# A change to a kernel

A Trainium2 kernel in Tile for eight cores. Each change is traced through the code before it is run; then its result is given, and at the end why.

## The inputs

From the reference program:

~~~python
kernel_name = 'mk_adj_resnorm_d4_adj_r2_b09a2d'
~~~

The reference program's inputs, by name, type and shape, before any split over the cores:

~~~text
x: bfloat16 [1354, 128]
adj: bfloat16 [1354, 1354]
L0_gnn_Wq: bfloat16 [1024, 128]
L0_gnn_Wk: bfloat16 [1024, 128]
L0_gnn_Wv: bfloat16 [1024, 128]
L0_gnn_Wo: bfloat16 [128, 1024]
L1_gnn_W: bfloat16 [128, 128]
L1_gnn_b: bfloat16 [128]
L2_gnn_kernel: bfloat16 [128, 128]
L2_gnn_bias: bfloat16 [128]
L3_gnn_v_node_feats: bfloat16 [4096, 128]
L3_gnn_uv_W1: bfloat16 [128, 128]
L3_gnn_uv_b1: bfloat16 [128]
L3_gnn_uv_W2: bfloat16 [128, 128]
L3_gnn_uv_b2: bfloat16 [128]
L3_gnn_uv_W3: bfloat16 [128, 128]
L3_gnn_uv_b3: bfloat16 [128]
L3_gnn_vu_W1: bfloat16 [128, 128]
L3_gnn_vu_b1: bfloat16 [128]
L3_gnn_vu_W2: bfloat16 [128, 128]
L3_gnn_vu_b2: bfloat16 [128]
L3_gnn_vu_W3: bfloat16 [128, 128]
L3_gnn_vu_b3: bfloat16 [128]
~~~

## The kernel

This version passes the check below.

~~~python
from contextlib import ExitStack, nullcontext
import math
import numpy as np
import ml_dtypes
import concourse.bass as bass
from concourse import mybir
from concourse.kernels.custom_comms import mesh
BF = mybir.dt.bfloat16
F32 = mybir.dt.float32
ACT = mybir.ActivationFunctionType
ALU = mybir.AluOpType
N, D, H, C = 1354, 128, 16, 8
L = 170
MP = 124
T = 11
GROUPS = [list(range(8))]
LIMIT = 76.0
SCALE = 128 ** -0.5
def input_shard_spec():
    return {}
def _consts():
    cb = np.zeros((128, 320), np.float32)
    cb[:, :128] = np.eye(128)
    cb[:, 128:256] = 1.0 / 128
    for p in range(128):
        for t in range(T):
            cb[p, 256 + t] = 1.0 if 11 * p + t < N else 0.0
        for i in range(16):
            cb[p, 272 + i] = 0.0 if (i % 2 == 1 and p >= 84 and (i // 2) % 4 < 3) else 1.0
        for v in range(4):
            cb[p, 288 + v] = 1.0 if (p // 8) % 4 == v else 0.0
        for r in range(8):
            cb[p, 304 + 2 * r] = 1.0 if r % 4 > 0 else 0.0
            cb[p, 305 + 2 * r] = 1.0 if r % 4 < 3 else 0.0
    cf = np.eye(128, dtype=np.float32) - 1.0 / 128
    return cb.astype(ml_dtypes.bfloat16), cf
def kernel(tc, ins, outs):
    nc = tc.nc
    out = outs[0]
    x, adj = ins["x"], ins["adj"]
    pid = nc.sync.partition_id()
    off = nc.sync.snap((pid * 677) // 4)
    base = nc.sync.snap((pid % 4) * 32)
    base_s = nc.scalar.snap((nc.scalar.partition_id() % 4) * 32)
    pid_v = nc.vector.partition_id()
    cb_np, cf_np = _consts()
    cbd = nc.inline_tensor(cb_np, name="cb")
    cfd = nc.inline_tensor(cf_np, name="cf")
    NCH = L * 128
    YS = (NCH + 16) * 8
    ybuf = nc.dram_tensor("ybuf", [3 * YS], BF)
    obuf = nc.dram_tensor("obuf", [(96 + NCH + 128) * 8], BF)
    def dr(t, offset, ap):
        return bass.AP(t, offset, ap)
    def sub(ap, offset, dims):
        return bass.AP(ap.tensor, ap.offset + offset, [ap.ap[0]] + dims)
    with (
        tc.sbuf_pool(name="const", bufs=1) as cp,
        tc.sbuf_pool(name="big", bufs=1) as big,
        ExitStack() as pe_order,
    ):
        cb = cp.tile([128, 320], BF, name="cb")
        cf = cp.tile([128, 128], F32, name="cf")
        ident = cb[:, 0:128]
        onesm = cb[:, 128:256]
        x2 = cp.tile([85, 2, 128], BF, name="x2")
        ar = cp.tile([85, 2, 1364], BF, name="ar")
        xT = cp.tile([128, L], BF, name="xT")
        wq = [cp.tile([128, 8, 128], BF, name=f"w{i}") for i in range(3)]
        wo = cp.tile([128, 1024], BF, name="wo")
        adjm = cp.tile([85, 16, L], BF, name="adjm")
        cbf = cp.tile([128, 64], F32, name="cbf")
        woT = cp.tile([128, 8, 128], BF, name="woT")
        dum = cp.tile([128, 1], F32, name="dum")
        zpad = cp.tile([16, 64], BF, name="zpad")
        warm = cp.tile([128, 128], BF, name="warm")
        ET = big.tile([128, 8, T, L], BF, name="ET")
        kT = [big.tile([128, T, MP], BF, name=f"kT{v}") for v in range(4)]
        kU = big.tile([128, T, MP], BF, name="kU")
        qT = big.tile([128, T * MP], BF, name="qT")
        Vx = big.tile([128, H, T, 32], BF, name="Vx")
        nc.vector.memset(zpad[:], 0.0)
        nc.gpsimd.dma_start(out=wq[2][:], in_=ins["L0_gnn_Wv"][:, :].rearrange("(p b) k -> p b k", b=8))
        nc.scalar.dma_start(out=cb[:], in_=cbd[:, :])
        nc.sync.dma_start(out=x2[:], in_=x[bass.ds(off, L), :].rearrange("(p s) d -> p s d", s=2))
        nc.sync.dma_start(out=ar[:, :, :N], in_=adj[bass.ds(off, L), :].rearrange("(p s) m -> p s m", s=2))
        nc.scalar.dma_start(out=wq[1][:], in_=ins["L0_gnn_Wk"][:, :].rearrange("(p b) k -> p b k", b=8))
        nc.scalar.dma_start(out=wq[0][:], in_=ins["L0_gnn_Wq"][:, :].rearrange("(p b) k -> p b k", b=8))
        nc.vector.memset(warm[:], 0.0)
        nc.vector.memset(ar[:, :, N:], 0.0)
        nc.gpsimd.memset(Vx[:].rearrange("p h t c -> p (h t c)").bitcast(F32), 0.0)
        nc.vector.tensor_copy(cbf[:], cb[:, 256:320])
        pe_order.enter_context(tc.manual_schedule(engines={mybir.EngineType.PE}))
        with (
            tc.psum_pool(name="psS", bufs=2) as psS,
            tc.psum_pool(name="psA", bufs=2) as psA,
        ):
            with tc.sbuf_pool(name="pro", bufs=1) as pro:
                pw = psA.tile([128, 512], F32, name="A")
                for _ in range(36):
                    nc.tensor.matmul(pw[:, :128], warm[:], warm[:], start=True, stop=True)
                nc.gpsimd.dma_start(out=dr(ybuf, NCH * 8, [[YS, 3], [64, 2], [1, 64]]), in_=zpad[:6])
                wT = [pro.tile([128, 1024], BF, name=f"wT{i}") for i in range(3)]
                def wtrans(i):
                    for h_, pool, nm, cpy in ((0, psS, "S", nc.vector.tensor_copy), (1, psA, "A", nc.scalar.copy)):
                        pt = pool.tile([128, 4, 128], BF, name=nm)
                        for b in range(4):
                            nc.tensor.transpose(pt[:, b, :], wq[i][:, 4 * h_ + b, :], ident)
                        cpy(wT[i][:].rearrange("k (j b) -> k b j", b=8)[:, 4 * h_:4 * h_ + 4], pt[:])
                def proj(i, q):
                    Y = (big if i == 2 else pro).tile([85, 2, 1024], BF, name=f"Y{i}")
                    for s_ in range(2):
                        for hlf in range(2):
                            ps = psA.tile([128, 512], F32, name="A")
                            nc.tensor.matmul(ps[:85, :], xT[:, 85 * s_:85 * s_ + 85], wT[i][:, 512 * hlf:512 * hlf + 512], start=True, stop=True)
                            (nc.scalar.copy if hlf else nc.vector.tensor_copy)(Y[:, s_, 512 * hlf:512 * hlf + 512], ps[:85, :])
                    q.dma_start(out=dr(ybuf, i * YS, [[1024, 85], [85 * 1024, 2], [1, 1024]]), in_=Y[:])
                def chunks(i, q, b_):
                    c_ = big.tile([MP, H, 88], BF, name=f"cc{i}")
                    q.dma_start(out=c_[:], in_=dr(ybuf, b_ * 8 + i * YS, [[88, MP], [N * 8, H], [1, 88]]))
                    return c_
                pt = psA.tile([128, 2, 128], BF, name="A")
                for s_ in range(2):
                    nc.tensor.transpose(pt[:, s_, :85], x2[:, s_, :], ident[:85, :85])
                nc.vector.tensor_copy(xT[:].rearrange("k (p s) -> k s p", s=2), pt[:, :, :85])
                wtrans(1)
                wtrans(0)
                proj(1, nc.sync)
                proj(0, nc.sync)
                kc = chunks(1, nc.sync, base)
                qc = chunks(0, nc.sync, base)
                wtrans(2)
                proj(2, nc.sync)
                vc = chunks(2, nc.sync, base)
                def flip(c_, dst):
                    c2 = pro.tile([MP, T, H, 8], BF, name="c2", bufs=2)
                    cv = c_[:].rearrange("p h (t c) -> p t h c", c=8)
                    for t0, nt, cpy in ((0, 6, nc.vector.tensor_copy), (6, 5, nc.scalar.copy)):
                        nc.vector.tensor_copy(c2[:, t0:t0 + nt], cv[:, t0:t0 + nt])
                        p_ = psA.tile([128, 6, 128], BF, name="A")
                        for j in range(nt):
                            nc.tensor.transpose(p_[:, j, :MP], c2[:, t0 + j].rearrange("p h c -> p (h c)"), ident[:MP, :MP])
                        cpy(dst[:, t0:t0 + nt], p_[:, :nt, :MP])
                Em = big.tile([128, T, L], BF, name="Em")
                def expo(t0, nt):
                    pt = psS.tile([128, 12, 2, 128], BF, name="S")
                    for t in range(t0, t0 + nt):
                        for s_ in range(2):
                            nc.tensor.transpose(pt[:MP, t, s_, :85], ar[:, s_, t::T][:, :MP], ident[:85, :85])
                    nc.scalar.activation(
                        Em[:MP, t0:t0 + nt, :].rearrange("p t (l s) -> p t l s", s=2),
                        pt[:MP, t0:t0 + nt, :, :85].rearrange("p t s l -> p t l s"), ACT.Exp, scale=2.0)
                expo(0, 6)
                flip(kc, kU)
                expo(6, 5)
                nc.vector.tensor_scalar(kT[0][:], kU[:], cbf[:, 32:33], None, ALU.mult)
                flip(qc, qT[:].rearrange("c (p t) -> c t p", t=T))
                lock = pro.tile([1, 8], BF, name="lock")
                landed = nc.gpsimd.tensor_copy(lock[:], qc[0:1, 0, 0:8])
                issue_q = tc.issue_after(landed.ins)
                with issue_q:
                  mesh.tile_mesh_allgather_device(
                      tc, ET[:MP].rearrange("p r t l -> p r (t l)"), Em[:MP].rearrange("p t l -> p (t l)"),
                      "R p f -> S p R f", replica_groups=GROUPS)
                for v in range(1, 4):
                    nc.vector.tensor_scalar(kT[v][:], kU[:], cbf[:, 32 + v:33 + v], None, ALU.mult)
                for g in range(4):
                    nc.vector.tensor_tensor(
                        Vx[:MP, g::4, :, 0:8],
                        vc[:, g::4, :].rearrange("p h (t c) -> p h t c", c=8),
                        cbf[:MP, :T].unsqueeze(1).unsqueeze(3).to_broadcast([MP, 4, T, 8]), ALU.mult)
                    nc.vector.tensor_copy(
                        Vx[:MP, g::4, :, 8], cbf[:MP, :T].unsqueeze(1).to_broadcast([MP, 4, T]))
            stat = big.tile([128, 4], BF, name="stat")
            safe = big.tile([1, 1], mybir.dt.int32, name="safe")
            gp = big
            Wall = cp.tile([128, 8, 128], BF, name="Wall")
            brow = cp.tile([1, 8, 128], BF, name="brow")
            onesr = cp.tile([1, L], BF, name="onesr")
            gate = kT[3][:, 0, 0:8]
            nc.gpsimd.tensor_copy(Wall[:, :, 0], gate)
            nc.gpsimd.tensor_copy(brow[:, :, 0], gate[0:1, :])
            nc.gpsimd.tensor_copy(wo[:, 0:8], gate)
            nc.gpsimd.tensor_copy(cf[:, 0:8], gate)
            nc.gpsimd.memset(onesr[:], 1.0)
            nc.sync.dma_start(out=wo[:], in_=ins["L0_gnn_Wo"][:, :])
            nc.sync.dma_start(out=cf[:], in_=cfd[:, :])
            wnames = ["L1_gnn_W", "L2_gnn_kernel"] + [f"L3_gnn_{d}_W{i}" for d in ("uv", "vu") for i in (1, 2, 3)]
            bnames = ["L1_gnn_b", "L2_gnn_bias"] + [f"L3_gnn_{d}_b{i}" for d in ("uv", "vu") for i in (1, 2, 3)]
            W = {}
            for i, nm in enumerate(wnames):
                W[nm] = Wall[:, i, :]
                nc.sync.dma_start(out=Wall[:, i, :], in_=ins[nm][:, :])
            for i, nm in enumerate(bnames):
                nc.sync.dma_start(out=brow[:, i, :], in_=ins[nm][:].unsqueeze(0))
            nc.sync.dma_start(out=dr(obuf, 0, [[48, 16], [1, 48]]), in_=zpad[:, :48])
            nc.sync.dma_start(out=dr(obuf, (96 + H * N) * 8, [[64, 16], [1, 64]]), in_=zpad[:, :64])
            epsc = cp.tile([128, 1], F32, name="epsc")
            halfW = cp.tile([128, 128], BF, name="halfW")
            nc.gpsimd.memset(epsc[:], 1e-5)
            nc.gpsimd.tensor_scalar(halfW[:], W["L1_gnn_W"], 0.5, None, ALU.mult)
            with tc.sbuf_pool(name="att", bufs=4) as att, nullcontext():
                pend = []
                step = [0]
                bg = []
                bg_ok = [0]
                def prep_w():
                    hold = []
                    for b0 in range(0, 8, 2):
                        def tr(b0=b0):
                            if not hold:
                                hold.append(psA.tile([128, 8, 128], BF, name="A"))
                            for b in (b0, b0 + 1):
                                nc.tensor.transpose(hold[0][:, b, :], wo[:, 128 * b:128 * b + 128], ident)
                            if b0 == 6:
                                nc.vector.tensor_copy(woT[:], hold[0][:])
                        bg.append(tr)
                def prep_adj(i0):
                    hold = []
                    for i in range(i0, i0 + 4):
                        def tr(i=i):
                            if not hold:
                                hold.append(psA.tile([85, 4, 2, 128], BF, name="A"))
                            pt = hold[0]
                            o = (677 * (i // 2)) // 4 + 85 * (i % 2)
                            for s_ in range(2):
                                nc.tensor.transpose(pt[:, i - i0, s_, :85], ar[:, s_, o:o + 85], ident[:85, :85])
                            if i == i0 + 3:
                                nc.vector.tensor_tensor(
                                    adjm[:, i0:i0 + 4, :].rearrange("p t (l s) -> p t s l", s=2), pt[:, :, :, :85],
                                    cbf[:85, 16 + i0:20 + i0].unsqueeze(2).unsqueeze(3).to_broadcast([85, 4, 2, 85]), ALU.mult)
                        bg.append(tr)
                def later(d, f):
                    pend.append((step[0] + d, f))
                def tick():
                    step[0] += 1
                    due = [e for e in pend if e[0] <= step[0]]
                    pend[:] = [e for e in pend if e[0] > step[0]]
                    for _, f in due:
                        f()
                    bg_ok[0] += 1
                    if bg and 15 <= bg_ok[0] <= 40 and step[0] > 45:
                        bg.pop(0)()
                def stats(after):
                    nc.gpsimd.memset(stat[:], 0.0)
                    for j, c_ in ((0, qc), (1, kc)):
                        n2 = big.tile([MP, H * T, 8], BF, name="n2")
                        nc.gpsimd.tensor_copy(n2[0:80, 0:8, 0], after[:, 0, 0, :])
                        cv = c_[:].rearrange("p h (t c) -> p (h t) c", c=8)
                        nc.gpsimd.tensor_tensor(n2[:], cv, cv, ALU.mult)
                        for w_ in (4, 2, 1):
                            nc.gpsimd.tensor_tensor(n2[:, :, :w_], n2[:, :, :w_], n2[:, :, w_:2 * w_], ALU.add)
                        nc.vector.reduce_max(stat[:MP, j:j + 1], n2[:, :, 0], mybir.AxisListType.X)
                    amx = big.tile([85, 4], F32, name="amx")
                    nc.vector.tensor_copy(amx[0:80, 0:4], after[:, 0, 0, 0:4])
                    for j in range(4):
                        nc.vector.tensor_reduce(
                            amx[:, j:j + 1], ar[:, j // 2, 682 * (j % 2):682 * (j % 2) + 682], mybir.AxisListType.X, ALU.max,
                            apply_absolute_value=True)
                    nc.vector.reduce_max(stat[:85, 2:3], amx[:], mybir.AxisListType.X)
                    stg = big.tile([128, 8, 4], BF, name="stg")
                    mesh.tile_mesh_allgather_device(tc, stg[:], stat[:], "R p f -> S p R f", replica_groups=GROUPS)
                    stm = big.tile([128, 4], BF, name="stm")
                    nc.vector.reduce_max(stm[:], stg[:].rearrange("p r j -> p j r"), mybir.AxisListType.X)
                    later(40, lambda: bound(stm))
                def bound(stm):
                    ps = psA.tile([1, 3, 128], F32, name="A")
                    for j in range(3):
                        nc.tensor.matmul(ps[:, j, :], stm[:, j:j + 1], ident, start=True, stop=True)
                    b_ = gp.tile([1, 8], F32, name="b_")
                    nc.vector.reduce_max(b_[:, 0:3], ps[:], mybir.AxisListType.X)
                    nc.vector.tensor_tensor(b_[:, 3:4], b_[:, 0:1], b_[:, 1:2], ALU.mult)
                    nc.vector.tensor_scalar(b_[:, 4:5], b_[:, 2:3], -2.0, LIMIT, ALU.mult, ALU.add)
                    nc.vector.tensor_tensor(b_[:, 5:6], b_[:, 4:5], b_[:, 4:5], ALU.mult)
                    nc.vector.scalar_tensor_tensor(b_[:, 6:7], b_[:, 3:4], SCALE * SCALE, b_[:, 5:6], ALU.mult, ALU.is_le)
                    nc.vector.tensor_scalar(b_[:, 4:5], b_[:, 4:5], 0.0, None, ALU.is_ge)
                    nc.vector.tensor_tensor(safe[:], b_[:, 6:7], b_[:, 4:5], ALU.mult)
                prep_w()
                for i0 in range(0, 16, 4):
                    prep_adj(i0)
                for g in range(4):
                    if g == 1:
                        later(20, lambda Og=Og: stats(Og))
                    bg_ok[0] = 0
                    OT = att.tile([128, 1360], BF, name="OT", bufs=2)
                    nc.gpsimd.memset(OT[:, N:], 1.0)
                    for R0, Rs, nR in ((0, 1, 3), (4, 1, 3), (3, 4, 2)):
                        w = L * nR
                        rsl = slice(R0, R0 + Rs * (nR - 1) + 1, Rs)
                        rstep = 169 if Rs == 1 else 677
                        accs = []
                        units = [(t, hh) for t in range(T) for hh in range(4)]
                        for c0 in range(0, 44, 3):
                            us = units[c0:c0 + 3]
                            nu = len(us)
                            S = psS.tile([128, 3, 512], F32, name="S")
                            for j, (t, hh) in enumerate(us):
                                qq = qT[32 * hh:32 * hh + 32, :]
                                nc.tensor.matmul(
                                    S[:MP, j, :w], kT[g][32 * hh:32 * hh + 32, t, :],
                                    sub(qq, (677 * R0) // 4, [[rstep, nR], [1, L]]), start=True, stop=True)
                            P = att.tile([MP, 3, w], BF, name="P", bufs=12)
                            P2 = att.tile([MP, 3, w], BF, name="P2", bufs=7)
                            nc.scalar.activation(P[:, :nu, :], S[:MP, :nu, :w], ACT.Exp, scale=SCALE)
                            for jj, (t, hh) in enumerate(us):
                                nc.vector.tensor_tensor(
                                    P2[:, jj, :].rearrange("p (r l) -> p r l", l=L),
                                    P[:, jj, :].rearrange("p (r l) -> p r l", l=L),
                                    ET[:MP, rsl, t, :], ALU.mult)
                            def pv(us=us, P2=P2, accs=accs, w=w, g=g):
                                if not accs:
                                    accs.append(psA.tile([128, 512], F32, name="A"))
                                acc = accs[0]
                                for j, (t, hh) in enumerate(us):
                                    nc.tensor.matmul(
                                        acc[32 * hh:32 * hh + 32, :w], Vx[:MP, 4 * hh + g, t, :], P2[:, j, :],
                                        start=(t == 0), stop=(t == T - 1))
                            n_ = step[0]
                            later(max(4, math.ceil(7.5 + 0.76 * n_) - n_), pv)
                            tick()
                        def ev(accs=accs, OT=OT, w=w, R0=R0, nR=nR, Rs=Rs):
                            acc = accs[0]
                            lw = 169 if Rs == 1 else L
                            nc.vector.tensor_copy(
                                sub(OT[:], (677 * R0) // 4, [[169 if Rs == 1 else 677, nR], [1, lw]]),
                                acc[:, :w].rearrange("c (r l) -> c r l", l=L)[:, :, :lw])
                        later(3 if step[0] > 20 else 7, ev)
                    Og = att.tile([80, 4, 17, 8], BF, name="Og", bufs=2)
                    rec = att.tile([80, 17, 4], F32, name="rec", bufs=2)
                    for k_, (t0, nt) in enumerate(((0, 6), (6, 6), (12, 5))):
                        hold = []
                        for j0 in range(0, nt, 2):
                            def flipO(OT=OT, t0=t0, js=range(j0, min(j0 + 2, nt)), hold=hold):
                                if not hold:
                                    hold.append(psA.tile([80, 6, 4, 32], BF, name="A"))
                                for j in js:
                                    nc.tensor.transpose(
                                        hold[0][:, j].rearrange("p a b -> p (a b)"),
                                        OT[:].rearrange("c (p t) -> c t p", t=17)[:, t0 + j, :], ident)
                            later(4 + (k_ * 3 + j0 // 2) * (g < 3), flipO)
                        def fin(t0=t0, nt=nt, Og=Og, rec=rec, g=g, hold=hold):
                            pm = hold[0]
                            nc.vector.reciprocal(rec[:, t0:t0 + nt, :], pm[:, :nt, :, 8])
                            nc.vector.tensor_tensor(
                                Og[:, :, t0:t0 + nt, :].rearrange("p h t c -> p t h c"), pm[:, :nt, :, 0:8],
                                rec[:, t0:t0 + nt, :].unsqueeze(3).to_broadcast([80, nt, 4, 8]), ALU.mult)
                        later(4 + (k_ * 3 + 2) * (g < 3), fin)
                    def st_(g=g, Og=Og):
                        for q, p0, np_, nt in ((0, 0, 40, 17), (1, 40, 39, 17), (0, 79, 1, 11)):
                            (nc.sync, nc.scalar if g == 3 else nc.sync)[q].dma_start(
                                out=dr(obuf, (96 + g * N + 17 * p0) * 8, [[136, np_], [4 * N * 8, 4], [1, 8 * nt]]),
                                in_=Og[p0:p0 + np_, :, 0:nt].rearrange("p h t c -> p h (t c)"))
                    later(14 if g < 3 else 5, st_)
                for _ in range(12):
                    tick()
        ok = nc.values_load(safe[0:1, 0:1], min_val=0, max_val=1, skip_runtime_bounds_check_because="a product of two comparison results, 0 or 1")
        with tc.If(ok == 0):
            with (
                tc.sbuf_pool(name="slow", bufs=1) as sl,
                tc.psum_pool(name="slp", bufs=1) as sp,
                tc.For_i(0, H, 1) as h,
            ):
                hT = []
                for c_ in (kc, qc):
                    p_ = sp.tile([8, 12, 128], BF, name="f")
                    for t in range(T):
                        nc.tensor.transpose(p_[:, t, :MP], c_[:, bass.ds(h, 1), 8 * t:8 * t + 8].rearrange("p o c -> p (o c)"), ident[:MP, :MP])
                    d_ = sl.tile([8, T * MP], BF, name=f"h{len(hT)}")
                    nc.vector.tensor_copy(d_[:].rearrange("c (p t) -> c t p", t=T), p_[:, :T, :MP])
                    hT.append(d_)
                vh = sl.tile([MP, T, 32], BF, name="vh")
                nc.vector.tensor_copy(vh[:], Vx[:MP, bass.ds(h, 1), :, :].rearrange("p o t c -> p (o t) c"))
                with tc.For_i(0, T, 1) as i:
                    ad = sl.tile([MP, T * MP], BF, name="ad")
                    nc.vector.memset(ad[:, N:], -1e30)
                    nc.sync.dma_start(out=ad[:, :N], in_=adj[bass.ds(i * 123, MP), :])
                    nc.vector.tensor_scalar(ad[:], ad[:], 2.0, None, ALU.mult)
                    qn = sl.tile([8, MP], BF, name="qn")
                    nc.vector.tensor_copy(qn[:], hT[1][:, bass.ds(i * 123, MP)])
                    S = sp.tile([128, 3, 512], F32, name="S")
                    kv = hT[0][:].rearrange("c (p t) -> c t p", t=T)
                    E = sl.tile([MP, T, MP], F32, name="E")
                    for b in range(3):
                        nt = min(4, T - 4 * b)
                        o_ = S[:MP, b, :MP * nt].rearrange("n (t p) -> n t p", p=MP)
                        nc.tensor.matmul(o_, qn[:], kv[:, 4 * b:4 * b + nt, :], start=True, stop=True)
                        nc.vector.scalar_tensor_tensor(
                            E[:, 4 * b:4 * b + nt, :], o_, SCALE,
                            ad[:].rearrange("n (p t) -> n t p", t=T)[:, 4 * b:4 * b + nt, :], ALU.mult, ALU.add)
                    mx = sl.tile([MP, 1], F32, name="mx")
                    nc.vector.tensor_reduce(mx[:], E[:], mybir.AxisListType.XY, ALU.max, negate=True)
                    Pb = sl.tile([MP, T, MP], BF, name="Pb")
                    nc.scalar.activation(Pb[:], E[:], ACT.Exp, bias=mx[:])
                    p_ = sp.tile([128, 12, 128], BF, name="t")
                    for t in range(T):
                        nc.tensor.transpose(p_[:MP, t, :MP], Pb[:, t, :], ident[:MP, :MP])
                    PT = sl.tile([MP, T, MP], BF, name="PT")
                    nc.vector.tensor_copy(PT[:], p_[:MP, :T, :MP])
                    O = sp.tile([128, 32], F32, name="O")
                    for t in range(T):
                        nc.tensor.matmul(O[:MP], PT[:, t, :], vh[:, t, :], start=(t == 0), stop=(t == T - 1))
                    nc.vector.reciprocal(mx[:], O[:MP, 8:9])
                    ob = sl.tile([MP, 8], BF, name="ob")
                    nc.vector.tensor_scalar(ob[:], O[:MP, 0:8], mx[:], None, ALU.mult)
                    nc.sync.dma_start(out=obuf[bass.ds((i * 123 + h * N + 96) * 8, MP * 8)].rearrange("(p c) -> p c", c=8), in_=ob[:])
        with (
            tc.sbuf_pool(name="tail", bufs=2) as tl,
            tc.psum_pool(name="psN", bufs=1) as psN,
            tc.psum_pool(name="psT", bufs=3) as psT,
        ):
            def dmy(n):
                pw = psN.tile([128, 128], F32, name="D")
                for _ in range(n):
                    nc.tensor.matmul(pw[:], warm[:], warm[:], start=True, stop=True)
            nc.scalar.activation(dum[:], epsc[:], ACT.Sqrt)
            Or0 = tl.tile([128, 1024], BF, name="Or0")
            Or1 = tl.tile([42, 1024], BF, name="Or1")
            nc.sync.dma_start(out=Or0[:], in_=dr(obuf, 768 - base * 8, [[1024, 128], [1, 1024]]))
            nc.scalar.dma_start(out=Or1[:], in_=dr(obuf, 768 - base_s * 8 + 128 * 1024, [[1024, 42], [1, 1024]]))
            OTr = tl.tile([128, 8, L], BF, name="OTr")
            dmy(44)
            for q_ in range(2):
                pt = psN.tile([128, 4, 256], BF, name=f"N{q_}")
                for j in range(4):
                    jb = 4 * q_ + j
                    nc.tensor.transpose(pt[:, j, 0:128], Or0[:, 128 * jb:128 * jb + 128], ident)
                    nc.tensor.transpose(pt[:, j, 128:170], Or1[:, 128 * jb:128 * jb + 128], ident[:42, :42])
                (nc.scalar.copy if q_ else nc.vector.tensor_copy)(OTr[:, 4 * q_:4 * q_ + 4], pt[:, :, :L])
            py = psT.tile([128, 176], F32, name="T")
            for jb in range(8):
                nc.tensor.matmul(py[:, :L], woT[:, jb, :], OTr[:, jb, :], start=(jb == 0), stop=(jb == 7))
            edge = tl.tile([128, 2], BF, name="edge", bufs=1)
            edges = tl.tile([128, 8, 2], BF, name="edges", bufs=1)
            nc.vector.tensor_copy(edge[:], py[:, 0:L:L - 1])
            mesh.tile_mesh_allgather_device(tc, edges[:], edge[:], "R p f -> S p R f", replica_groups=GROUPS)
            zt = tl.tile([128, L], F32, name="zt")
            nc.vector.tensor_tensor(zt[:], py[:, :L], xT[:], ALU.add)
            emask = tl.tile([128, 2], F32, name="emask", bufs=1)
            nc.vector.tensor_copy(emask[:], cbf[:, bass.ds(48 + 2 * pid_v, 2)])
            prv = edges[:].rearrange("p r f -> p (r f)")[:, bass.ds(nc.vector.snap(((pid_v + 7) % 8) * 2 + 1), 1)]
            nxt = edges[:].rearrange("p r f -> p (r f)")[:, bass.ds(nc.vector.snap(((pid_v + 1) % 8) * 2), 1)]
            nc.vector.scalar_tensor_tensor(zt[:, 0:1], prv, emask[:, 0:1], zt[:, 0:1], ALU.mult, ALU.add)
            nc.vector.scalar_tensor_tensor(zt[:, L - 1:L], nxt, emask[:, 1:2], zt[:, L - 1:L], ALU.mult, ALU.add)
            def nat(rhs, *aT):
                pn = [psN.tile([85, 128], F32, name=f"N{s_}") for s_ in range(2)]
                for s_ in range(2):
                    for i, a in enumerate(aT):
                        nc.tensor.matmul(pn[s_][:], a[:, 85 * s_:85 * s_ + 85], rhs,
                                         start=(i == 0), stop=(i == len(aT) - 1))
                return pn
            def gather(send):
                X = tl.tile([85, 8, 2, 128], BF, name="X")
                mesh.tile_mesh_allgather_device(
                    tc, X[:].rearrange("p r s d -> p r (s d)"), send[:].rearrange("p s d -> p (s d)"),
                    "R p f -> S p R f", replica_groups=GROUPS)
                dmy(20)
                return X
            def evac_send(pn):
                send = tl.tile([85, 2, 128], BF, name="send")
                nc.scalar.copy(send[:, 0], pn[0][:])
                nc.vector.tensor_copy(send[:, 1], pn[1][:])
                return send
            def biased(j):
                ps = psT.tile([128, 176], F32, name="T")
                nc.tensor.matmul(ps[:, :L], brow[:, j, :], onesr[:], start=True, stop=False)
                return ps
            def adjmm(X, ps):
                for i in range(16):
                    nc.tensor.matmul(ps[:, :L], X[:, i // 2, i % 2, :], adjm[:, i, :], start=False, stop=(i == 15))
                return ps
            def lin(ps, Wt, *rhs):
                for i, a in enumerate(rhs):
                    nc.tensor.matmul(ps[:, :L], Wt, a[:, :L], start=False, stop=(i == len(rhs) - 1))
                return ps
            def silu2(ps):
                th = tl.tile([128, L], F32, name="th")
                u = tl.tile([128, L], F32, name="u")
                nc.scalar.activation(th[:], ps[:, :L], ACT.Tanh, scale=0.5)
                nc.vector.tensor_copy(u[:], ps[:, :L])
                return th, u
            def leaky(ps):
                r_ = tl.tile([128, L], BF, name="lr")
                l_ = tl.tile([128, L], BF, name="ll")
                nc.scalar.activation(r_[:], ps[:, :L], ACT.Relu, scale=0.99)
                nc.vector.tensor_scalar(l_[:], ps[:, :L], 0.01, None, ALU.mult)
                return r_, l_
            def ln_send(zt, rhs, last=False):
                pc = psT.tile([128, 176], F32, name="T")
                nc.tensor.matmul(pc[:, :L], cf[:], zt[:], start=True, stop=True)
                sq = tl.tile([128, L], BF, name="sq")
                zb = tl.tile([128, L], BF, name="zb")
                nc.scalar.activation(sq[:], pc[:, :L], ACT.Square)
                nc.vector.tensor_copy(zb[:], pc[:, :L])
                pvn = psN.tile([85, 2], F32, name="V")
                for s_ in range(2):
                    nc.tensor.matmul(pvn[:, s_:s_ + 1], sq[:, 85 * s_:85 * s_ + 85], onesm[:, 0:1], start=True, stop=True)
                pn = nat(rhs, zb)
                rs = tl.tile([85, 2], F32, name="rs")
                nc.scalar.activation(rs[:], pvn[:], ACT.Sqrt, bias=epsc[:85])
                nc.vector.reciprocal(rs[:], rs[:])
                send = tl.tile([85, 2, 128], BF, name="send")
                nc.scalar.activation(send[:, 0], pn[0][:], ACT.Copy, scale=rs[:, 0:1])
                nc.vector.tensor_scalar(send[:, 1], pn[1][:], rs[:, 1:2], None, ALU.mult)
                if last:
                    return gather(send), None
                pv_ = psT.tile([128, 176], F32, name="T")
                nc.tensor.matmul(pv_[:, :L], onesm[:], sq[:], start=True, stop=True)
                X = gather(send)
                rb = tl.tile([128, L], F32, name="rb")
                nc.scalar.activation(rb[:], pv_[:, :L], ACT.Sqrt, bias=epsc[:])
                rb2 = tl.tile([128, L], F32, name="rb2")
                nc.vector.reciprocal(rb2[:], rb[:])
                xr = tl.tile([128, L], F32, name="xres")
                nc.vector.tensor_tensor(xr[:], pc[:, :L], rb2[:], ALU.mult)
                return X, xr, rb
            X, xr, rb = ln_send(zt, W["L1_gnn_W"])
            nc.scalar.activation(dum[:], rb[:, 0:1], ACT.Tanh)
            th, u = silu2(adjmm(X, biased(0)))
            s = tl.tile([128, L], BF, name="s")
            nc.vector.scalar_tensor_tensor(s[:], th[:], 1.0, u[:], ALU.add, ALU.mult)
            X = gather(evac_send(nat(halfW[:], s)))
            th, u = silu2(adjmm(X, biased(0)))
            nc.scalar.activation(dum[:], th[:, 0:1], ACT.Sqrt, bias=epsc[:], scale=0.0)
            zt = tl.tile([128, L], F32, name="zt")
            nc.vector.scalar_tensor_tensor(zt[:], th[:], 1.0, u[:], ALU.add, ALU.mult)
            nc.vector.scalar_tensor_tensor(zt[:], zt[:], 0.5, xr[:], ALU.mult, ALU.add)
            X, xr, _ = ln_send(zt, W["L2_gnn_kernel"])
            ps = adjmm(X, biased(1))
            zt = tl.tile([128, L], F32, name="zt")
            nc.vector.scalar_tensor_tensor(zt[:], ps[:, :L], 0.0, xr[:], ALU.max, ALU.add)
            X, x3, _ = ln_send(zt, W["L3_gnn_uv_W1"])
            x3k = tl.tile([128, L], F32, name="x3k", bufs=1)
            nc.gpsimd.tensor_copy(x3k[:], x3[:])
            for rd in range(5):
                d, nd, bo = ("uv", "vu", 2) if rd % 2 == 0 else ("vu", "uv", 5)
                a = leaky(adjmm(X, biased(bo)))
                dmy(3)
                a = leaky(lin(biased(bo + 1), W[f"L3_gnn_{d}_W2"], *a))
                dmy(3)
                ps = lin(biased(bo + 2), W[f"L3_gnn_{d}_W3"], *a)
                if rd < 4:
                    a = leaky(ps)
                    dmy(3)
                    X = gather(evac_send(nat(W[f"L3_gnn_{nd}_W1"], *a)))
                else:
                    r_ = tl.tile([128, L], F32, name="th")
                    zt = tl.tile([128, L], F32, name="zt")
                    nc.scalar.activation(r_[:], ps[:, :L], ACT.Relu, scale=0.99)
                    nc.vector.scalar_tensor_tensor(zt[:], ps[:, :L], 0.01, x3k[:], ALU.mult, ALU.add)
                    nc.vector.tensor_tensor(zt[:], zt[:], r_[:], ALU.add)
            X, _ = ln_send(zt, ident, last=True)
            oap = out[:, :]
            for i, (s_, a_) in enumerate(((0, 0), (1, 0), (0, 1), (1, 1))):
                n_ = 85 - s_
                eng = (nc.sync, nc.scalar)[i % 2]
                eng.dma_start(
                    out=bass.AP(oap.tensor, oap.offset + (677 * a_ + 85 * s_) * 128, [[128, n_], [169 * 128, 4], [1, 128]]),
                    in_=X[:n_, 4 * a_:4 * a_ + 4, s_, :])
            for a_ in range(2):
                r0 = 677 * a_ + 676
                (nc.sync, nc.scalar)[a_].dma_start(out=out[r0:r0 + 1, :], in_=X[84:85, 4 * a_ + 3, 1, :])
~~~

## The check

Each version is built for the chip and then run in the instruction-level simulator with its race detector on. The run must end, and the outputs must be finite and agree with the reference within bounds. A version can fail by a data race, a semaphore race, a deadlock, NaN or inf, wrong values, a read of memory that it has not written, or a refusal by the build. The simulator fills memory that was never written with NaN and refuses most reads of bytes that still belong to an earlier tile. Tile gives a tile its slot at its first write; tiles of one tag take their slots in the order in which the code first writes them, while other ready work may be reordered; a deadlock over slots is found when the kernel is built. The race detector takes semaphore waits and drains, with what follows from them, as order. Queue order serves between TensorE's matmuls and transposes, except in the row-tile case below; on another engine it does not order a compute instruction's write after an earlier compute instruction's read, whatever the distance. It also counts as data races, when nothing orders them, two engines on one PSUM bank and 32-partition quadrant, reads included; two matmuls from different row tiles of one tiling mode into one bank and quadrant; and two Pool instructions in which different Q7 cores both read or both write the same 16 partitions, the cores being counted from each operand's start partition. A wait on an engine's compute instruction covers its earlier compute instructions. Most reads of SBUF or PSUM bytes last written under another tensor's name are refused, padding included.

## Change 1, to the kernel above

~~~diff
--- before.py
+++ after.py
@@ -14,7 +14,7 @@
 MP = 124
 T = 11
 GROUPS = [list(range(8))]
-LIMIT = 76.0
+LIMIT = 64.0
 SCALE = 128 ** -0.5
 def input_shard_spec():
     return {}
@@ -203,33 +203,33 @@
                 pend = []
                 step = [0]
                 bg = []
+                cur = [None]
                 bg_ok = [0]
                 def prep_w():
                     hold = []
-                    for b0 in range(0, 8, 2):
-                        def tr(b0=b0):
+                    for b in range(8):
+                        def tr(b=b):
                             if not hold:
                                 hold.append(psA.tile([128, 8, 128], BF, name="A"))
-                            for b in (b0, b0 + 1):
-                                nc.tensor.transpose(hold[0][:, b, :], wo[:, 128 * b:128 * b + 128], ident)
-                            if b0 == 6:
+                            nc.tensor.transpose(hold[0][:, b, :], wo[:, 128 * b:128 * b + 128], ident)
+                            if b == 7:
                                 nc.vector.tensor_copy(woT[:], hold[0][:])
                         bg.append(tr)
                 def prep_adj(i0):
                     hold = []
                     for i in range(i0, i0 + 4):
-                        def tr(i=i):
-                            if not hold:
-                                hold.append(psA.tile([85, 4, 2, 128], BF, name="A"))
-                            pt = hold[0]
-                            o = (677 * (i // 2)) // 4 + 85 * (i % 2)
-                            for s_ in range(2):
+                        for s_ in range(2):
+                            def tr(i=i, s_=s_):
+                                if not hold:
+                                    hold.append(psA.tile([85, 4, 2, 128], BF, name="A"))
+                                pt = hold[0]
+                                o = (677 * (i // 2)) // 4 + 85 * (i % 2)
                                 nc.tensor.transpose(pt[:, i - i0, s_, :85], ar[:, s_, o:o + 85], ident[:85, :85])
-                            if i == i0 + 3:
-                                nc.vector.tensor_tensor(
-                                    adjm[:, i0:i0 + 4, :].rearrange("p t (l s) -> p t s l", s=2), pt[:, :, :, :85],
-                                    cbf[:85, 16 + i0:20 + i0].unsqueeze(2).unsqueeze(3).to_broadcast([85, 4, 2, 85]), ALU.mult)
-                        bg.append(tr)
+                                if i == i0 + 3 and s_ == 1:
+                                    nc.vector.tensor_tensor(
+                                        adjm[:, i0:i0 + 4, :].rearrange("p t (l s) -> p t s l", s=2), pt[:, :, :, :85],
+                                        cbf[:85, 16 + i0:20 + i0].unsqueeze(2).unsqueeze(3).to_broadcast([85, 4, 2, 85]), ALU.mult)
+                            bg.append(tr)
                 def later(d, f):
                     pend.append((step[0] + d, f))
                 def tick():
@@ -239,7 +239,7 @@
                     for _, f in due:
                         f()
                     bg_ok[0] += 1
-                    if bg and 15 <= bg_ok[0] <= 40 and step[0] > 45:
+                    if bg and 22 <= bg_ok[0] <= 37 and step[0] > 45:
                         bg.pop(0)()
                 def stats(after):
                     nc.gpsimd.memset(stat[:], 0.0)
@@ -252,18 +252,22 @@
                             nc.gpsimd.tensor_tensor(n2[:, :, :w_], n2[:, :, :w_], n2[:, :, w_:2 * w_], ALU.add)
                         nc.vector.reduce_max(stat[:MP, j:j + 1], n2[:, :, 0], mybir.AxisListType.X)
                     amx = big.tile([85, 4], F32, name="amx")
-                    nc.vector.tensor_copy(amx[0:80, 0:4], after[:, 0, 0, 0:4])
-                    for j in range(4):
+                    def part(j):
+                        nc.vector.tensor_copy(amx[:, j:j + 1], cur[0][0:85, 0, 0:1])
                         nc.vector.tensor_reduce(
                             amx[:, j:j + 1], ar[:, j // 2, 682 * (j % 2):682 * (j % 2) + 682], mybir.AxisListType.X, ALU.max,
                             apply_absolute_value=True)
-                    nc.vector.reduce_max(stat[:85, 2:3], amx[:], mybir.AxisListType.X)
-                    stg = big.tile([128, 8, 4], BF, name="stg")
-                    mesh.tile_mesh_allgather_device(tc, stg[:], stat[:], "R p f -> S p R f", replica_groups=GROUPS)
+                    def share():
+                        nc.vector.reduce_max(stat[:85, 2:3], amx[:], mybir.AxisListType.X)
+                        stg = big.tile([128, 8, 4], BF, name="stg")
+                        mesh.tile_mesh_allgather_device(tc, stg[:], stat[:], "R p f -> S p R f", replica_groups=GROUPS)
+                        bg.append(lambda: bound(stg))
+                    for j in range(4):
+                        later(3 * j + 3, lambda j=j: part(j))
+                    later(16, share)
+                def bound(stg):
                     stm = big.tile([128, 4], BF, name="stm")
                     nc.vector.reduce_max(stm[:], stg[:].rearrange("p r j -> p j r"), mybir.AxisListType.X)
-                    later(40, lambda: bound(stm))
-                def bound(stm):
                     ps = psA.tile([1, 3, 128], F32, name="A")
                     for j in range(3):
                         nc.tensor.matmul(ps[:, j, :], stm[:, j:j + 1], ident, start=True, stop=True)
@@ -301,6 +305,7 @@
                                     sub(qq, (677 * R0) // 4, [[rstep, nR], [1, L]]), start=True, stop=True)
                             P = att.tile([MP, 3, w], BF, name="P", bufs=12)
                             P2 = att.tile([MP, 3, w], BF, name="P2", bufs=7)
+                            cur[0] = P2
                             nc.scalar.activation(P[:, :nu, :], S[:MP, :nu, :w], ACT.Exp, scale=SCALE)
                             for jj, (t, hh) in enumerate(us):
                                 nc.vector.tensor_tensor(
@@ -329,28 +334,28 @@
                     rec = att.tile([80, 17, 4], F32, name="rec", bufs=2)
                     for k_, (t0, nt) in enumerate(((0, 6), (6, 6), (12, 5))):
                         hold = []
-                        for j0 in range(0, nt, 2):
-                            def flipO(OT=OT, t0=t0, js=range(j0, min(j0 + 2, nt)), hold=hold):
+                        for j0 in range(nt):
+                            def flipO(OT=OT, t0=t0, js=(j0,), hold=hold):
                                 if not hold:
                                     hold.append(psA.tile([80, 6, 4, 32], BF, name="A"))
                                 for j in js:
                                     nc.tensor.transpose(
                                         hold[0][:, j].rearrange("p a b -> p (a b)"),
                                         OT[:].rearrange("c (p t) -> c t p", t=17)[:, t0 + j, :], ident)
-                            later(4 + (k_ * 3 + j0 // 2) * (g < 3), flipO)
+                            later(4 + (t0 + j0) * (g < 3), flipO)
                         def fin(t0=t0, nt=nt, Og=Og, rec=rec, g=g, hold=hold):
                             pm = hold[0]
                             nc.vector.reciprocal(rec[:, t0:t0 + nt, :], pm[:, :nt, :, 8])
                             nc.vector.tensor_tensor(
                                 Og[:, :, t0:t0 + nt, :].rearrange("p h t c -> p t h c"), pm[:, :nt, :, 0:8],
                                 rec[:, t0:t0 + nt, :].unsqueeze(3).to_broadcast([80, nt, 4, 8]), ALU.mult)
-                        later(4 + (k_ * 3 + 2) * (g < 3), fin)
+                        later(4 + (t0 + nt - 1) * (g < 3), fin)
                     def st_(g=g, Og=Og):
                         for q, p0, np_, nt in ((0, 0, 40, 17), (1, 40, 39, 17), (0, 79, 1, 11)):
                             (nc.sync, nc.scalar if g == 3 else nc.sync)[q].dma_start(
                                 out=dr(obuf, (96 + g * N + 17 * p0) * 8, [[136, np_], [4 * N * 8, 4], [1, 8 * nt]]),
                                 in_=Og[p0:p0 + np_, :, 0:nt].rearrange("p h t c -> p h (t c)"))
-                    later(14 if g < 3 else 5, st_)
+                    later(22 if g < 3 else 5, st_)
                 for _ in range(12):
                     tick()
         ok = nc.values_load(safe[0:1, 0:1], min_val=0, max_val=1, skip_runtime_bounds_check_because="a product of two comparison results, 0 or 1")
@@ -406,10 +411,10 @@
         with (
             tc.sbuf_pool(name="tail", bufs=2) as tl,
             tc.psum_pool(name="psN", bufs=1) as psN,
-            tc.psum_pool(name="psT", bufs=3) as psT,
+            tc.psum_pool(name="psT", bufs=2) as psT,
         ):
             def dmy(n):
-                pw = psN.tile([128, 128], F32, name="D")
+                pw = psN.tile([128, 128], F32, name="V")
                 for _ in range(n):
                     nc.tensor.matmul(pw[:], warm[:], warm[:], start=True, stop=True)
             nc.scalar.activation(dum[:], epsc[:], ACT.Sqrt)
@@ -448,50 +453,53 @@
                         nc.tensor.matmul(pn[s_][:], a[:, 85 * s_:85 * s_ + 85], rhs,
                                          start=(i == 0), stop=(i == len(aT) - 1))
                 return pn
-            def gather(send):
+            def gather(send, j=None):
+                ps = None if j is None else biased(j)
                 X = tl.tile([85, 8, 2, 128], BF, name="X")
                 mesh.tile_mesh_allgather_device(
                     tc, X[:].rearrange("p r s d -> p r (s d)"), send[:].rearrange("p s d -> p (s d)"),
                     "R p f -> S p R f", replica_groups=GROUPS)
-                dmy(20)
-                return X
+                dmy(28)
+                return X, ps
             def evac_send(pn):
                 send = tl.tile([85, 2, 128], BF, name="send")
                 nc.scalar.copy(send[:, 0], pn[0][:])
                 nc.vector.tensor_copy(send[:, 1], pn[1][:])
                 return send
-            def biased(j):
-                ps = psT.tile([128, 176], F32, name="T")
+            def biased(j, name="T"):
+                ps = psT.tile([128, 176], F32, name=name)
                 nc.tensor.matmul(ps[:, :L], brow[:, j, :], onesr[:], start=True, stop=False)
                 return ps
-            def adjmm(X, ps):
+            def adjmm(X, j):
+                X, ps = X
                 for i in range(16):
                     nc.tensor.matmul(ps[:, :L], X[:, i // 2, i % 2, :], adjm[:, i, :], start=False, stop=(i == 15))
                 return ps
-            def lin(ps, Wt, *rhs):
+            def lin(pss, Wt, *rhs):
                 for i, a in enumerate(rhs):
-                    nc.tensor.matmul(ps[:, :L], Wt, a[:, :L], start=False, stop=(i == len(rhs) - 1))
-                return ps
+                    for ps in pss:
+                        nc.tensor.matmul(ps[:, :L], Wt, a[:, :L], start=False, stop=(i == len(rhs) - 1))
+                return pss
             def silu2(ps):
                 th = tl.tile([128, L], F32, name="th")
                 u = tl.tile([128, L], F32, name="u")
                 nc.scalar.activation(th[:], ps[:, :L], ACT.Tanh, scale=0.5)
                 nc.vector.tensor_copy(u[:], ps[:, :L])
                 return th, u
-            def leaky(ps):
+            def leaky(ps, ps2):
                 r_ = tl.tile([128, L], BF, name="lr")
                 l_ = tl.tile([128, L], BF, name="ll")
                 nc.scalar.activation(r_[:], ps[:, :L], ACT.Relu, scale=0.99)
-                nc.vector.tensor_scalar(l_[:], ps[:, :L], 0.01, None, ALU.mult)
+                nc.vector.tensor_scalar(l_[:], ps2[:, :L], 0.01, None, ALU.mult)
                 return r_, l_
-            def ln_send(zt, rhs, last=False):
+            def ln_send(zt, rhs, j=None, last=False):
                 pc = psT.tile([128, 176], F32, name="T")
                 nc.tensor.matmul(pc[:, :L], cf[:], zt[:], start=True, stop=True)
                 sq = tl.tile([128, L], BF, name="sq")
                 zb = tl.tile([128, L], BF, name="zb")
                 nc.scalar.activation(sq[:], pc[:, :L], ACT.Square)
                 nc.vector.tensor_copy(zb[:], pc[:, :L])
-                pvn = psN.tile([85, 2], F32, name="V")
+                pvn = psN.tile([85, 2], F32, name="N2")
                 for s_ in range(2):
                     nc.tensor.matmul(pvn[:, s_:s_ + 1], sq[:, 85 * s_:85 * s_ + 85], onesm[:, 0:1], start=True, stop=True)
                 pn = nat(rhs, zb)
@@ -502,10 +510,10 @@
                 nc.scalar.activation(send[:, 0], pn[0][:], ACT.Copy, scale=rs[:, 0:1])
                 nc.vector.tensor_scalar(send[:, 1], pn[1][:], rs[:, 1:2], None, ALU.mult)
                 if last:
-                    return gather(send), None
+                    return gather(send)[0], None
                 pv_ = psT.tile([128, 176], F32, name="T")
                 nc.tensor.matmul(pv_[:, :L], onesm[:], sq[:], start=True, stop=True)
-                X = gather(send)
+                X = gather(send, j)
                 rb = tl.tile([128, L], F32, name="rb")
                 nc.scalar.activation(rb[:], pv_[:, :L], ACT.Sqrt, bias=epsc[:])
                 rb2 = tl.tile([128, L], F32, name="rb2")
@@ -513,40 +521,43 @@
                 xr = tl.tile([128, L], F32, name="xres")
                 nc.vector.tensor_tensor(xr[:], pc[:, :L], rb2[:], ALU.mult)
                 return X, xr, rb
-            X, xr, rb = ln_send(zt, W["L1_gnn_W"])
+            X, xr, rb = ln_send(zt, W["L1_gnn_W"], 0)
             nc.scalar.activation(dum[:], rb[:, 0:1], ACT.Tanh)
-            th, u = silu2(adjmm(X, biased(0)))
+            th, u = silu2(adjmm(X, 0))
             s = tl.tile([128, L], BF, name="s")
             nc.vector.scalar_tensor_tensor(s[:], th[:], 1.0, u[:], ALU.add, ALU.mult)
-            X = gather(evac_send(nat(halfW[:], s)))
-            th, u = silu2(adjmm(X, biased(0)))
+            X = gather(evac_send(nat(halfW[:], s)), 0)
+            th, u = silu2(adjmm(X, 0))
             nc.scalar.activation(dum[:], th[:, 0:1], ACT.Sqrt, bias=epsc[:], scale=0.0)
             zt = tl.tile([128, L], F32, name="zt")
             nc.vector.scalar_tensor_tensor(zt[:], th[:], 1.0, u[:], ALU.add, ALU.mult)
             nc.vector.scalar_tensor_tensor(zt[:], zt[:], 0.5, xr[:], ALU.mult, ALU.add)
-            X, xr, _ = ln_send(zt, W["L2_gnn_kernel"])
-            ps = adjmm(X, biased(1))
+            X, xr, _ = ln_send(zt, W["L2_gnn_kernel"], 1)
+            ps = adjmm(X, 1)
             zt = tl.tile([128, L], F32, name="zt")
             nc.vector.scalar_tensor_tensor(zt[:], ps[:, :L], 0.0, xr[:], ALU.max, ALU.add)
-            X, x3, _ = ln_send(zt, W["L3_gnn_uv_W1"])
+            X, x3, _ = ln_send(zt, W["L3_gnn_uv_W1"], 2)
             x3k = tl.tile([128, L], F32, name="x3k", bufs=1)
             nc.gpsimd.tensor_copy(x3k[:], x3[:])
             for rd in range(5):
                 d, nd, bo = ("uv", "vu", 2) if rd % 2 == 0 else ("vu", "uv", 5)
-                a = leaky(adjmm(X, biased(bo)))
-                dmy(3)
-                a = leaky(lin(biased(bo + 1), W[f"L3_gnn_{d}_W2"], *a))
-                dmy(3)
-                ps = lin(biased(bo + 2), W[f"L3_gnn_{d}_W3"], *a)
+                ps = adjmm(X, bo)
+                nxt = [biased(bo + 1, "T"), biased(bo + 1, "U")]
+                dmy(4)
+                lin(nxt, W[f"L3_gnn_{d}_W2"], *leaky(ps, ps))
+                ps = nxt
+                nxt = [biased(bo + 2, "T"), biased(bo + 2, "U")]
+                dmy(4)
+                lin(nxt, W[f"L3_gnn_{d}_W3"], *leaky(*ps))
+                ps = nxt
                 if rd < 4:
-                    a = leaky(ps)
-                    dmy(3)
-                    X = gather(evac_send(nat(W[f"L3_gnn_{nd}_W1"], *a)))
+                    dmy(6)
+                    X = gather(evac_send(nat(W[f"L3_gnn_{nd}_W1"], *leaky(*ps))), 7 - bo)
                 else:
                     r_ = tl.tile([128, L], F32, name="th")
                     zt = tl.tile([128, L], F32, name="zt")
-                    nc.scalar.activation(r_[:], ps[:, :L], ACT.Relu, scale=0.99)
-                    nc.vector.scalar_tensor_tensor(zt[:], ps[:, :L], 0.01, x3k[:], ALU.mult, ALU.add)
+                    nc.scalar.activation(r_[:], ps[0][:, :L], ACT.Relu, scale=0.99)
+                    nc.vector.scalar_tensor_tensor(zt[:], ps[1][:, :L], 0.01, x3k[:], ALU.mult, ALU.add)
                     nc.vector.tensor_tensor(zt[:], zt[:], r_[:], ALU.add)
             X, _ = ln_send(zt, ident, last=True)
             oap = out[:, :]
~~~

### Trace

1. Hunks in order.
- `LIMIT` 76 to 64: a threshold in `bound`.
- `cur` list added; `prep_w` and `prep_adj` queue one transpose per tick (psA tag A, `woT`, `adjm`).
- bg window 15..40 becomes 22..37.
- `stats` is split into `part`, `share` and a queued `bound(stg)` (`amx`, `stat`, `stg`, `stm`).
- `cur[0] = P2`.
- `flipO` does one transpose per tick; `fin` moves; `st_` goes from 14 to 22.
- Tail PSUM: psT has 2 bufs and a new tag U; `dmy` uses tag V; `pvn` uses tag N2.
- `gather` opens the bias group itself; `lin` writes two tiles; `leaky` reads two; the index j is passed along.

2. Does the bg queue drain? `prep_w` adds 8 closures and four `prep_adj` calls add 8 each, 40 in all, plus `bound`. Each g makes 3 × 15 = 45 ticks, and `bg_ok` is reset per g. Steps 1..45 are barred by `step[0] > 45`, so g = 1, 2, 3 offer 16 pops each, 48 in total. g=1 does w at 22..29 and adj i0=0 at 30..37. g=2 does i0=4 and 8. g=3 does i0=12 at 22..29 and `bound` at 30, step 165. All 41 run, so `woT`, `adjm` and `safe` are all written.

3. Do the closures bind correctly? `tr(i=i, s_=s_)` freezes both indices; `hold` and `i0` belong to one call. The evacuation fires at `i == i0 + 3 and s_ == 1`, the last of eight. In `prep_w` it fires at `b == 7`. Every column read has been written. A bf16 transpose of 85 columns also zeroes element 85, which lies in the 128 stride and is not read.

4. Could three psA tiles be live at once, with PE in manual order and two slots? Take g≥1 starting at step s. `pv` delay is 4, since 7.5 − 0.24n ≤ 4 from n=15. Accumulators live s+4..s+18, s+19..s+33, s+34..s+48, one at a time: `ev` is due at block end + 3 and the next first `pv` at + 4. The flips of the previous g start at s+4: hold 0 s+4..s+9, hold 1 s+10..s+15, hold 2 s+16..s+20. `fin` is due at 4 + t0 + nt − 1 = 9, 15, 20, appended after its last `flipO`, so it runs after it. bg tiles occupy s+22..29 and s+30..37. The maximum is one accumulator plus one other. At s+4 the old accumulator has gone at s+3.

5. The end: for g=3, s=180, `ev` is due at 183, all flips and `fin`s at 184 in append order, `st_` at 185. Holds 0, 1, 2 follow each other with `fin` between. Twelve ticks reach 192, so nothing remains pending. In g<3, `st_` at s+22 follows the last `fin` at s+20; at 14 it would have read unwritten `Og`, but 22 was set.

6. `Og` and `stats`: queued at step 45 for 65, the tick of `fin` for k=2, which was appended earlier. `after[:, 0, 0, :]` is t=0, written by the k=0 `fin` at 54.

7. `part(j)` at 68, 71, 74, 77: who wrote `cur[0][0:85, 0, 0:1]`? In the same iteration `cur[0] = P2` precedes the multiplication loop, whose jj=0 writes `P2[:, 0, :]` on all 124 partitions, and `tick()` comes after. So the byte is written under this P2's name. The copy is [85,1] bf16 to fp32, SBUF to SBUF on VectorE, and legal. The reduce then overwrites the same `amx` column. `share` at 81 reads four written columns.

8. `later` called inside a running callback appends to `pend` after `pend[:]` was rebuilt, while the loop walks `due`; nothing is lost. `share` appends `bound` at step 81 behind a queue still holding entries. `stm` is now written in `bound` from `stg`, which the gather filled. `safe` is read after.

9. `LIMIT` 64 only makes the test stricter. If it sent the input to the slow branch, that branch computes the same attention with a max subtraction.

10. Tail PSUM banks: psN has V, N0, N1, N2 at one each = 4. psT has T and U at two each = 4. Sum 8 of 8; `psS` and `psA` are closed before. `N0` as [128,4,256] bf16 is exactly 2 KiB. It fits.

11. T with two slots: could the early `biased` in `gather` deadlock? In `ln_send`, `pc` and `pv_` hold both slots when `biased(j)` is issued. `pc` ends with `xr`, coded later. `xr` needs `rb2`, `rb`, `pv_`; the `pv_` matmul precedes `biased` on PE. None needs `biased` or `X`. So PE waits, ScalarE and VectorE proceed, and the slot frees: a stall, no cycle. `pv_` itself takes the slot of `py`, whose readers feed `zt`, needed by `pc` anyway.

12. The rounds: T order is bias ps, nxt (bo+1), nxt (bo+2), bias for the next gather. nxt (bo+2) needs the release of ps, read by `leaky(ps, ps)`, which `lin` already waits for. The gather's bias comes after `leaky(*ps)`, since arguments are evaluated first, and needs nxt T (bo+1), read earlier. U alternates likewise. No cycle there.

13. Accumulation: the bias matmul has start=True in its own bank; the later matmuls have start=False. The Trainium skill's PSUM page says `first_mm` clears bits only in its own bank and quadrants; `dmy` starts in V, the twins in T and U, so open groups stay intact. `lin` gives each twin the same two products.

14. Bias indices: `ln_send` passes 0, 0 (by gather), 1, 2. Round 0 has bo=2; then 7−2 = 5, 7−5 = 2, and so on, matching each bo. `adjmm` unpacks `X, ps`; the last call returns `gather(send)[0]`. `nxt` is rebound only after the `edges` use has been issued.

15. Collisions: `leaky(ps, ps)` has ScalarE and VectorE reading one bank, but one tensor, which Tile serialises; the twins use separate banks.

16. Weighing: no fault is found. The riskiest new access is the bias matmul taking the slot of `pv_`; it closes because `nc.scalar.activation(rb[:], pv_[:, :L], ACT.Sqrt, bias=epsc[:])` depends only on earlier PE work. Next is the read of `cur[0]`, closed by the jj=0 multiplication before `tick()`. A pass is forecast.

Verdict before the run: it passes the check (chance of passing: 85 in 100).

### Result

The version passed the check.

## Why change 1 passed

A near version deadlocked:

~~~text
concourse.bass_interp.DeadlockException: Deadlock detected!
Tile OT_2305 (needed by I-2306, InstMemset from kernel.py::290) is waiting for a slot of tag 'OT' (without tag= or offset=, a tile's tag is its name) of pool 'att' (bufs=2); all of that tag's slots are held by OT_1652, OT_979.
Tile A_1705 (needed by I-1706, InstMatmult from kernel.py::320) is waiting for a slot of tag 'A' (without tag= or offset=, a tile's tag is its name) of pool 'psA' (bufs=2); all of that tag's slots are held by A_1555, A_1703.
If the tiles on a line above must be live at the same time, raise bufs= for their tag or give some of them another tag.
[cut]
~~~

From that version to this one:

~~~diff
--- before.py
+++ after.py
@@ -240,5 +240,5 @@
                         f()
                     bg_ok[0] += 1
-                    if bg and 22 <= bg_ok[0] <= 42 and step[0] > 45:
+                    if bg and 22 <= bg_ok[0] <= 37 and step[0] > 45:
                         bg.pop(0)()
                 def stats(after):
@@ -262,5 +262,5 @@
                         stg = big.tile([128, 8, 4], BF, name="stg")
                         mesh.tile_mesh_allgather_device(tc, stg[:], stat[:], "R p f -> S p R f", replica_groups=GROUPS)
-                        later(20, lambda: bound(stg))
+                        bg.append(lambda: bound(stg))
                     for j in range(4):
                         later(3 * j + 3, lambda j=j: part(j))
~~~

PSUM tag `A` in `psA` has two slots, and PE runs in code order under `manual_schedule`, so three overlapping tiles with pending PE work cannot be built. Let s be the step count at which a group starts. Its accumulator and the previous group's flips both open at s+4, and flips last to s+20. Background tiles must therefore open later and close within their group.

`22 <= bg_ok[0] <= 37` gives 16 pops per group, and every background tile takes eight closures (`bound` takes one). In group 1, `prep_w` takes 22..29 and the first `prep_adj` 30..37. No tile crosses into the next group.

The near version's `<= 42` gave 21 pops. The second `prep_adj` opened at 38, got five closures and waited for 22 of group 2. The ids fit: counted back through the code from OT_1652, A_1555 is the tile opened at tick 38, A_1703 the flip tile and A_1705 the accumulator, both opened 51 to 53 ids after OT_1652. The accumulator waits for A_1555, whose remaining transposes come later in PE order.

`later(20, lambda: bound(stg))` put `bound` at step 101, inside an accumulator (94..108) and a flip tile (100..105): a second cycle by the code, alone not run. `bg.append` moves it to step 165. The slot rule comes from the message; the order from the code.

On a chip. No chip run of this version is shown, and a pass in the simulator leaves that open.

The trace in hindsight. The forecast was right. Step 4 decided it, with step 2: the counts of 22..29 and 30..37 show each background tile opened and finished inside one group, and "The maximum is one accumulator plus one other" follows. Recounting gives the same accumulator spans, flip spans and `fin` ticks. The trace did not say that 16 pops being two whole tiles is what makes this hold. Step 16 put the bias matmul in `gather` first, which closes as stated, but the near failure lay in the `psA` tiles. The pass settles the doubts of steps 10 to 12 about PSUM space and slot cycles in the tail.

To carry over. When background work with a shared PSUM tile is cut into one closure per tick, check that the pops allowed per window are a whole number of tiles, and that at every busy tick the open tiles of that tag, here one accumulator and one other, do not outnumber its slots, since PE in fixed order cannot step over a missing slot.
